# A change to a kernel

A Trainium2 kernel in raw Bass. Each change is traced through the code before it is run; then its result is given, and at the end why.

## The inputs

From the reference program:

~~~python
kernel_name = 'mk_early_fusion_embed_d1_tok_img768_r4_867a82'
~~~

The reference program's inputs, by name, type and shape:

~~~text
x: float32 [32, 3, 96, 96]
x_txt: int32 [32, 128]
L0_tok_stem_w: float32 [96, 3, 4, 4]
L0_tok_stem_b: float32 [96]
L0_tok_bn1_g: float32 [96]
L0_tok_bn1_b: float32 [96]
L0_tok_bn1_m: float32 [96]
L0_tok_bn1_v: float32 [96]
L0_tok_off_w: float32 [32, 96, 4, 4]
L0_tok_off_b: float32 [32]
L0_tok_dcn_w: float32 [192, 96, 4, 4]
L0_tok_dcn_b: float32 [192]
L0_tok_bn2_g: float32 [192]
L0_tok_bn2_b: float32 [192]
L0_tok_bn2_m: float32 [192]
L0_tok_bn2_v: float32 [192]
L0_txt_weight: float32 [50257, 192]
L0_attn_Wq: float32 [192, 192]
L0_attn_bq: float32 [192]
L0_attn_Wk: float32 [192, 192]
L0_attn_bk: float32 [192]
L0_attn_Wv: float32 [192, 192]
L0_attn_bv: float32 [192]
L0_attn_Wo: float32 [192, 192]
L0_attn_bo: float32 [192]
L0_ffn_w1: float32 [512, 192, 16]
L0_ffn_w2: float32 [192, 512, 16]
~~~

## The kernel

This version passes the check below. Parts that the changes do not touch are left out, as marked.

~~~python
from contextlib import ExitStack
import concourse.bass as bass
from concourse import mybir
ALU = mybir.AluOpType
ACT = mybir.ActivationFunctionType
F32 = mybir.dt.float32
F32R = mybir.dt.float32r
BF16 = mybir.dt.bfloat16
I32 = mybir.dt.int32
AX_X = mybir.AxisListType.X
P = 128
B = 32
D = 192
D0, D1 = 128, 64
C1 = 96
K = 4
TAPS = K * K
# ... lines 18 to 20 left out
VIS = HO * HO
TXT = 128
TOK = VIS + TXT
ROWS = TOK // 2
PAIRS = B // 2
PT = 2 * TOK
# ... lines 27 to 30 left out
PIXC = ROWC * HS
NPIXC = -(-HS // ROWC)
PADPIX = NPIXC * PIXC
LASTPIX = PIX - (NPIXC - 1) * PIXC
HEADS, DH = 12, 16
HG = HEADS // 4
# ... lines 37 to 45 left out
SPL_BIAS = (4.0 * 13.0 / 8.0 + 3.0) / 4.0 - 0.5
# ... lines 47 to 49 left out
    def __init__(self, engine, sem, base=0):
        self.engine, self.sem, self.base, self.n = engine, sem, base, 0
# ... lines 52 to 60 left out
    def sb(name, shape, dt=F32):
        return stack.enter_context(nc.sbuf_tensor(name, shape, dt))
    def ps(name, shape):
        return stack.enter_context(nc.psum_tensor(name, shape, F32))
    def sem(name):
        return stack.enter_context(nc.semaphore(name))
# ... lines 67 to 87 left out
def stem_phase(nc, patches, stem_w, vec_in, ident_in, inv, shift, hT_all, pix_scr, txt_idx, table, txt_scr):
    with ExitStack() as stack:
        sb, ps, sem = memories(nc, stack)
# ... lines 91 to 109 left out
        patch_zeroed, ones_set = sem("stem_patch_zeroed"), sem("stem_ones")
# ... lines 111 to 125 left out
        def _(sp):
# ... lines 127 to 130 left out
            sp.wait_ge(ones_set, 2)
# ... lines 132 to 170 left out
        def _(dve):
# ... lines 172 to 175 left out
            for u in range(2):
                nc.vector.memset(patch[u][KPAD:KPAD + 1, :], 1.0).then_inc(ones_set, 1)
            dve.wait_ge(vectors_in, 48)
            fold_norms(nc, dve, s, bn_pow, vec, std, inv, half, shift)
            nc.vector.tensor_scalar(w_rows[0:C1, 0:PATCH], w_rows[0:C1, 0:PATCH], inv[0:C1, 0:1], None,
                                    ALU.mult).then_inc(w_scaled, 1)
# ... lines 182 to 184 left out
            def image(t, u, first):
# ... lines 186 to 204 left out
                nc.vector.tensor_tensor(q[:, :], e[:, :], q[:, :], ALU.add).then_inc(q_done, 1)
# ... lines 206 to 211 left out
        def _(pe):
# ... lines 213 to 215 left out
            pe.wait_ge(ones_set, 2)
            def image(t, u, first):
# ... lines 218 to 224 left out
                for c in range(NPIXC):
                    last = nc.tensor.matmul(pix[0:PIXC, u, c * C1:(c + 1) * C1],
                                            x[0:KPAD + 1, c * PIXC:(c + 1) * PIXC], w[0:KPAD + 1, :],
                                            start=True, stop=True)
                last.then_inc(stem_done, 1)
# ... lines 230 to 235 left out
        def _(act):
            def image(t, u, first):
# ... lines 238 to 241 left out
                nc.scalar.activation(y, chan[0:C1, u % 2, :, 0:PIX // 2], ACT.Copy, scale=SLOPE).then_inc(scaled, 1)
# ... lines 243 to 249 left out
def offset_phase(nc, off_w, off_vec, grid, hT_all, pos_scr):
    GI = 8
    NG = B // GI
    C2 = 2 * TAPS
    with ExitStack() as stack:
        sb, ps, sem = memories(nc, stack)
# ... lines 256 to 276 left out
        def _(pe):
            pe.wait_ge(weights_in, 48)
            taps = hT_all[0:C1, :].rearrange("p (b i r j s) -> p r s b i j", b=B, i=HO, r=K, j=HO, s=K)
            for kk in range(TAPS):
                for g in range(NG):
                    last = nc.tensor.matmul(acc[g * C2:(g + 1) * C2, 0:GI * VIS], w[0:C1, kk, :],
                                            taps[:, kk // K, kk % K, g * GI:(g + 1) * GI],
                                            start=(kk == 0), stop=(kk == TAPS - 1))
            last.then_inc(conv_done, 1)
        @block.vector
        def _(dve):
            dve.wait_ge(weights_in, 48)
            dve.wait_ge(conv_done, 1)
            nc.vector.scalar_tensor_tensor(pos[:, :], acc[:, 0:GI * VIS], bias[:, 0:1], base[:, :],
                                           ALU.add, ALU.add).then_inc(pos_ready, 1)
def sample_phase(nc, pos_scr, pix_neg, pix_scr, samp_all):
    S2 = SAMPLES // 2
    with ExitStack() as stack:
        sb, ps, sem = memories(nc, stack)
# ... lines 296 to 335 left out
        def _(dve):
            def weigh(t, u, first):
                s = Step(dve, clipped, 2 * (2 * t + u))
                dve.wait_ge(dist, 2 * t + u + 1)
                s.mark(nc.vector.tensor_scalar(hx[u][0:PIXC, :], hx[u][0:PIXC, :], 1.0, 1.0, ALU.min, ALU.subtract))
                s.run(nc.vector.tensor_scalar(dy[u][0:PIXC], dy[u][0:PIXC], 1.0, 1.0, ALU.min, ALU.subtract))
                if not first:
                    dve.wait_ge(product, 2 * t + u - 1)
                nc.vector.tensor_tensor(wt[0:PIXC, u], dy[u][0:PIXC],
                                        hx[u][0:PIXC, :].rearrange("p (a n) -> p a n", a=1)
                                        .to_broadcast([PIXC, NPIXC, SAMPLES]), ALU.mult).then_inc(weights, 1)
# ... lines 347 to 352 left out
        def _(act):
# ... lines 354 to 364 left out
            def store(t, u):
                act.wait_ge(product, 2 * t + u + 1)
                nc.scalar.activation(
                    samp_all[0:C1, :, bass.ds((2 * t + u) * VIS, VIS)],
                    acc[0:C1, u, :, 0:S2].rearrange("p h (k n) -> p h k n", n=VIS), ACT.Copy).then_inc(stored, 1)
# ... lines 370 to 378 left out
        def _(pe):
            def image(t, u, first):
# ... lines 381 to 384 left out
                for half in range(2):
                    for c in range(NPIXC):
                        rows = PIXC if c < NPIXC - 1 else LASTPIX
                        last = nc.tensor.matmul(acc[0:C1, u, half, 0:S2], h[u][0:rows, c * C1:(c + 1) * C1],
                                                wt[0:rows, u, c, half * S2:(half + 1) * S2],
                                                start=(c == 0), stop=(c == NPIXC - 1))
                last.then_inc(product, 1)
# ... lines 392 to 396 left out
def deform_phase(nc, dcn_w, ident_in, inv, shift, samp_all, vis_scr):
    with ExitStack() as stack:
        sb, ps, sem = memories(nc, stack)
        w = sb("deform_weights", [P, TAPS, D])
# ... lines 401 to 403 left out
        rows = sb("deform_rows", [P, 2, D])
        spread = ps("deform_spread", [P, 512])
        tok = sb("deform_tokens", [P, VT, D])
        acc = ps("deform_acc", [P, 4, 512])
        vectors_in = sem("deform_in")
        ident_here, ones_set = sem("deform_identity_in"), sem("deform_ones_set")
# ... lines 410 to 424 left out
        def _(pool):
            pool.memset(ones[:], 1.0).then_inc(ones_set, 1)
        @block.tensor
        def _(pe):
            pe.wait_ge(ones_set, 1)
            pe.wait_ge(diag_ready, 4)
            for j in range(4):
                last = nc.tensor.matmul(spread[:, j * C1:(j + 1) * C1], ones[0:C1, :], diag[0:C1, j, :],
                                        start=True, stop=True)
            last.then_inc(spread_ready, 1)
            pe.wait_ge(vectors_in, 16)
            for t in range(VT):
                if t >= 4:
                    pe.wait_ge(step, 3 * (t - 4) + 1)
                for kk in range(TAPS):
                    last = nc.tensor.matmul(acc[:, t % 4, 0:D], samp_all[0:C1, kk, t * P:(t + 1) * P],
                                            w[0:C1, kk, :], start=(kk == 0), stop=(kk == TAPS - 1))
                last.then_inc(product, 1)
        @block.vector
        def _(dve):
            dve.wait_ge(ident_here, 16)
            for j in range(4):
                of = (inv, shift)[j // 2]
                nc.vector.tensor_scalar(diag[0:C1, j, :], ident[0:C1, 0:C1], of[0:C1, j % 2 + 1:j % 2 + 2], None,
                                        ALU.mult).then_inc(diag_ready, 1)
            dve.wait_ge(spread_ready, 1)
            nc.vector.tensor_copy(rows[:], spread[:, 0:2 * D].rearrange("p (j d) -> p j d", j=2)).then_inc(rows_ready, 1)
            dve.wait_ge(rows_ready, 1)
            s = Step(dve, step)
            for t in range(VT):
                dve.wait_ge(product, t + 1)
                y = tok[:, t, :]
                s.run(nc.vector.tensor_tensor(y, acc[:, t % 4, 0:D], rows[:, 0, :], ALU.mult))
                s.run(nc.vector.tensor_tensor(y, y, rows[:, 1, :], ALU.add))
                s.run(nc.vector.scalar_tensor_tensor(y, y, SLOPE, y, ALU.mult, ALU.max))
                dve.sem_inc(tok_ready, 1)
def layer_stats(nc, dve, s, held, x, stats, mv, ve):
# ... lines 462 to 465 left out
    for n in range(4):
        last = s.mark(nc.vector.bn_aggr(mv[0:ROWS, n, :], stats[0:ROWS, n, :]))
    s.after(last)
    s.mark(nc.vector.tensor_scalar(ve[0:ROWS, :], mv[0:ROWS, :, 1], EPS, None, ALU.add))
def layer_rest(nc, dve, s, pow_done, pow_count, x, xn, mv, ve, rstd, tmp):
    s.n = LN_VAR
    dve.wait_ge(pow_done, pow_count)
    s.run(nc.vector.tensor_tensor(tmp[0:ROWS, :], rstd[0:ROWS, :], rstd[0:ROWS, :], ALU.mult))
    s.run(nc.vector.tensor_tensor(tmp[0:ROWS, :], tmp[0:ROWS, :], ve[0:ROWS, :], ALU.mult))
    s.run(nc.vector.tensor_scalar(tmp[0:ROWS, :], tmp[0:ROWS, :], -0.5, 1.5, ALU.mult, ALU.add))
    s.run(nc.vector.tensor_tensor(rstd[0:ROWS, :], rstd[0:ROWS, :], tmp[0:ROWS, :], ALU.mult))
    for n in range(4):
        last = nc.vector.tensor_scalar(xn[0:ROWS, n, 0:D], x[0:ROWS, n, :], mv[0:ROWS, n, 0:1],
                                       rstd[0:ROWS, n:n + 1], ALU.subtract, ALU.mult)
        if n < 3:
            s.mark(last)
    return last
LN_VAR = 9
LN_STEPS = 16
def attend_phase(nc, a, vis_scr, txt_scr, h_scr, w_raw, w1_in):
    SCALE = DH ** -0.5
    SC = HG * TOK
    PIECES = 3
    WINDOW = ([(p, slice(65 + 32 * p, TOK)) for p in range(PIECES)] + [(2, slice(0, 17))],
              [(p, slice(0, min(49 + 32 * p, TOK - 65))) for p in range(PIECES)] + [(0, slice(TOK - 17, TOK))])
# ... lines 491 to 499 stand in the diff
        piece = sb("window_piece", [P, PIECES, ROWS])
        pieceb = sb("window_piece_bf16", [P, PIECES, ROWS], BF16)
        mask = sb("window_mask", [P, 2, PIECES, TOK])
        maskb = sb("window_mask_bf16", [P, 2, PIECES, TOK], BF16)
        pick = sb("attend_pick", [P, HG, ROWS])
        pickr = sb("attend_pick_r", [P, HG, ROWS], F32R)
        minus_low = sb("attend_minus_low", [P, 2])
        minus_half = sb("attend_half", [P, 4])
        ones = sb("attend_ones", [P, 32])
        x = [sb(f"attend_x{u}", [P, 4, D]) for u in range(2)]
        resid = [sb(f"attend_resid{u}", [P, 4, D]) for u in range(2)]
# ... lines 511 to 517 stand in the diff
        mx = sb("attend_max", [P, 2, 4, 32])
        mh = sb("attend_max_high", [P, TOK], F32R)
        mT = sb("attend_max_split", [P, TOK], F32R)
        prT = sb("attend_probs", [P, 2, HEADS, TOK])
        total = sb("attend_total", [P, SC])
        rec = sb("attend_rec", [P, SC])
        oT = sb("attend_oT", [P, HG, TOK])
        h2 = [sb(f"attend_h{u}", [P, 4, D]) for u in range(2)]
        sc = ps("scores_by_query", [P, 2, 512])
        tp = ps("scores_by_key", [P, 4, 512])
        xb = ps("attend_spare", [P, 2, 512])
# ... lines 529 to 534 stand in the diff
        filled = [sem(f"spare_filled{i}") for i in range(2)]
        split = sem("attend_split")
        emptied = [sem(f"spare_emptied{i}") for i in range(2)]
        by_query, by_key = sem("attend_by_query"), sem("attend_by_key")
        maxed, doubled, exped = sem("attend_maxed"), sem("attend_doubled"), sem("attend_exped")
        inverted = sem("attend_inverted")
        h_ready = sem("attend_h_ready")
# ... lines 542 to 548 stand in the diff
        START = dict(X=(0, 1), Q=(2, 3, 4), K=(5, 6, 7), V=(8, 9), MAX=10)
        SPLIT0, SPLITS = 2 * HG + 1, 2 * HG + 2
        SKIPPED = X + Q + K_ + V + (MAX[1],)
        def use(t, k):
            n = len(START["X"] + START["Q"] + START["K"] + START["V"]) // 2 + NX // 2 * t + k // 2
            if isinstance(t, int):
                n += t == 0 and k == 0
                past = SKIPPED + X[:1] if t == PAIRS else [j for j in SKIPPED if j < k] if t == PAIRS - 1 else []
                n -= sum(j % 2 == k % 2 for j in past)
            return k % 2, n
        def start(k):
            return k % 2, k // 2
        @block.sync
        def _(sp):
            for dst, src in loads:
                sp.dma_start(dst[:], src).then_inc(const_in, 16)
            vis = vis_scr.rearrange("(b v) d -> v b d", v=VIS)
            txt = txt_scr.rearrange("(b v) d -> v b d", v=TXT)
            rest = ROWS - VIS
            def load(t, u):
# ... lines 569 to 571 left out
                sp.dma_start(even[VIS:ROWS], txt[0:rest, b, :]).then_inc(x_in[u], 16)
                sp.dma_start(odd[0:ROWS], txt[rest:TXT, b, :]).then_inc(x_in[u], 16)
            def leave(t, u):
                sp.wait_ge(h_ready, 2 * t + 2)
                sp.dma_start(h_scr[bass.ds(t * PT, PT), :].rearrange("(n p) d -> p n d", p=ROWS),
# ... lines 577 to 591 left out
        def _(pool):
            pool.memset(minus_half[:, :], -0.5).then_inc(half_set, 1)
            pool.memset(mx[:], 0.0).then_inc(zeros_set, 1)
            pool.memset(ones[:], 1.0).then_inc(ones_set, 1)
            for u in range(2):
                pool.memset(va[u][:], 0.0).then_inc(zeros_set, 1)
# ... lines 598 to 604 stand in the diff
                t = 2 * tt + u
                pool.wait_ge(ln, LN_STEPS * t + LN_VAR)
                pool.tensor_tensor(rstd[0:ROWS, :], ve[0:ROWS, :], minus_half[0:ROWS, :], ALU.pow).then_inc(pow_done, 1)
                if not (isinstance(tt, int) and tt == 0):
                    pool.wait_ge(h_ready, 2 * t - 2)
                pool.tensor_tensor(resid[u][0:ROWS], x[u][0:ROWS],
                                   bo[0:ROWS, :, :].to_broadcast([ROWS, 4, D]), ALU.add).then_inc(resid_ready, 1)
# ... lines 612 to 614 left out
                for u in range(2):
                    pair(tt, u)
        @block.vector
        def _(dve):
            dve.wait_ge(const_in, CONSTS)
# ... lines 620 to 625 stand in the diff
                layer_stats(nc, dve, Step(dve, ln, LN_STEPS * (2 * tt + u)), dve_held, x[u], stats, mv, ve)
            def norm_out(tt, u, turned):
                t = 2 * tt + u
                if turned is not None:
                    bank, c = turned
                    dve.wait_ge(filled[bank], c + 1)
# ... lines 632 to 640 left out
                dve.wait_ge(maxed, 4 * a + 4)
                nc.vector.tensor_copy(mx[0:ROWS, :, :, HG:2 * HG], mx[0:ROWS, :, :, 0:HG]).then_inc(doubled, 1)
            def low(at, count, dst, high, factor):
                bank, c = at
                cols = dst.shape[-1]
# ... lines 646 to 651 stand in the diff
                low(at, count, k2[u][:, g, :], k1[u][:, g, :], -1.0)
            def low_max(at, count):
                low(at, count, mT[:], mh[:], minus_low[:, 1:2])
            def values(u, i, at):
                bank, c = at
                dve.wait_ge(filled[bank], c + 1)
                nc.vector.tensor_copy(va[u][0:ROWS, 2 * i:2 * i + 2, :, 0:DH],
                                      xb[0:ROWS, bank, 0:2 * D].rearrange("p (n h d) -> p n h d", n=2, d=DH)
                                      ).then_inc(emptied[bank], 1)
            def invert(g, at):
                bank, c = at
                dve.wait_ge(emptied[bank], c + 1)
                cols = slice(g * TOK, (g + 1) * TOK)
                nc.vector.reciprocal(rec[:, cols], total[:, cols]).then_inc(inverted, 1)
            def weigh(a, at):
                bank, c = at
                dve.wait_ge(filled[bank], c + 1)
                dve.wait_ge(inverted, HG * a + HG)
                nc.vector.tensor_tensor(oT[:], xb[:, bank, 0:SC].rearrange("p (g n) -> p g n", n=TOK),
                                        rec[:].rearrange("p (g n) -> p g n", n=TOK), ALU.mult).then_inc(emptied[bank], 1)
            def residual(u, i, at):
                bank, c = at
                dve.wait_ge(filled[bank], c + 1)
                nc.vector.tensor_tensor(h2[u][0:ROWS, 2 * i:2 * i + 2, :],
                                        xb[0:ROWS, bank, 0:2 * D].rearrange("p (n d) -> p n d", n=2),
                                        resid[u][0:ROWS, 2 * i:2 * i + 2, :], ALU.add).then_inc(emptied[bank], 1)
                dve.wait_ge(emptied[bank], c + 1)
                dve.sem_inc(h_ready, 1)
            def pair(tt, u, first=False, more=True, more2=True):
                t = 2 * tt + u
                v = 1 - u
                splits = SPLIT0 + SPLITS * t
                for i in range(2):
                    nxt = 2 * t + i + 1
                    for q in range(4):
                        if i == 0 or more:
                            maximum(nxt, q)
                        if i == 1 and more2 and q == 0:
                            norm_in(tt + 1, u)
                        if q == 1:
                            if i == 1:
                                if not (isinstance(tt, int) and tt == 0):
                                    dve.wait_ge(h_out[u], 16 * tt)
                                dve.wait_ge(resid_ready, t + 1)
                                residual(u, 0, use(t, Y[1]))
                                if more2:
# ... lines 698 to 703 stand in the diff
                                low_q(v, 1, use(t, Q[1]), splits + 2)
                            else:
                                values(v, 0, use(t, V[0]))
                    if i == 0 or more:
                        double(nxt)
                    if i == 0 and more:
                        low_q(v, 2, use(t, Q[2]), splits + 3)
                    if i == 0 or more:
                        low_max(use(t, MAX[i]), splits + (8 if i == 1 else 4 if more else 1))
                    if i == 1 and more:
                        values(v, 1, use(t, V[1]))
                    for g in range(HG):
                        invert(g, use(t, SUM[i]))
                        if i == 0 and more:
                            low_k(v, g, use(t, K_[g]), splits + 5 + g)
# ... lines 719 to 724 stand in the diff
                low_k(0, g, start(START["K"][g]), HG + g + 1)
            for i in range(2):
                values(0, i, start(START["V"][i]))
            for q in range(4):
                maximum(0, q)
            double(0)
            low_max(start(START["MAX"]), SPLIT0)
            norm_in(0, 1)
            norm_out(0, 1, start(START["X"][1]))
# ... lines 734 to 736 left out
                for u in range(2):
                    pair(tt, u)
            pair(PAIRS // 2 - 1, 0, more2=False)
            pair(PAIRS // 2 - 1, 1, more=False, more2=False)
            residual(1, 1, use(PAIRS, Y[0]))
# ... lines 742 to 752 stand in the diff
                nc.scalar.activation(dst, xb[:, bank, 0:dst.shape[-1]], ACT.Copy).then_inc(split, 1)
            def sums(at):
                bank, c = at
                act.wait_ge(filled[bank], c + 1)
                nc.scalar.activation(total[:], xb[:, bank, 0:SC], ACT.Copy).then_inc(emptied[bank], 1)
# ... lines 758 to 761 left out
            def pair(tt, u, more=True):
                t = 2 * tt + u
                v = 1 - u
                for i in range(2):
                    expo(2 * t + i, 0)
                    if i == 0 and more:
                        for j in range(2):
                            turned(j, use(t, X[j]))
                    expo(2 * t + i, 1)
                    if i == 0 and more:
                        for g in range(2):
                            high(qh[:, g, :], use(t, Q[g]))
                    if i == 0 and more:
                        high(qh[:, 2, :], use(t, Q[2]))
                    sums(use(t, SUM[i]))
                    if i == 0 or more:
                        high(mh[:], use(t, MAX[i]))
                    if i == 0 and more:
                        for g in range(HG):
                            high(k1[v][:, g, :], use(t, K_[g]))
            for i in range(2):
                turned(i, start(START["X"][i]))
            for g in range(HG):
                high(qh[:, g, :], start(START["Q"][g]))
            for g in range(HG):
                high(k1[0][:, g, :], start(START["K"][g]))
            high(mh[:], start(START["MAX"]))
            for u in range(2):
                pair(0, u)
            with act.Fori(1, PAIRS // 2 - 1) as tt:
                for u in range(2):
                    pair(tt, u)
            pair(PAIRS // 2 - 1, 0)
            pair(PAIRS // 2 - 1, 1, more=False)
# ... lines 796 to 802 stand in the diff
                if not (isinstance(c, int) and c == 0):
                    pe.wait_ge(emptied[bank], c)
                return bank
            def read(*at):
                for bank, c in at:
                    pe.wait_ge(emptied[bank], c + 1)
            def turn_x(t, i, at):
                d, rows = ((0, D0), (D0, D1))[i]
                if i == 0:
                    pe.wait_ge(xn_ready, t + 1)
                bank = claim(at)
                pe.sem_inc(pe_held, 1)
                for n in range(4):
# ... lines 816 to 833 stand in the diff
                if not (first and q == 0):
                    pe.wait_ge(maxed, 4 * a + q)
                for g in range(HG):
                    for k in (k1[u], k2[u]):
                        for j in range(2):
                            r = slice(64 * h + 32 * j, 64 * h + 32 * j + 32)
# ... lines 840 to 844 left out
            def add_mask(scores, n, tiles, stop):
                for p, cols in WINDOW[n]:
                    for row, bank in tiles:
                        r = slice(32 * row, 32 * row + 32)
                        last = nc.tensor.matmul(
                            scores[0:ROWS, bank, 0:SC].rearrange("p (g n) -> p g n", n=TOK)[:, :, cols],
                            pieceb[r, p, :],
                            maskb[r, n, p:p + 1, cols].to_broadcast([32, HG, cols.stop - cols.start]),
                            start=False, stop=(stop and (p, cols) == WINDOW[n][-1]))
                return last
            def keys_scores(a, u, i, c, most, first=False):
                if not (first and c == 0):
                    pe.wait_ge(exped, 2 * a + c)
                for g in range(HG):
                    for k in (k1[u], k2[u]):
                        for j in range(4):
                            r = slice(32 * j, 32 * j + 32)
# ... lines 862 to 868 left out
                for g in range(HG):
                    for j in range(4):
                        r = slice(32 * j, 32 * j + 32)
                        last = nc.tensor.matmul(tp[0:ROWS, j, g * TOK:(g + 1) * TOK], pickr[r, g, :], mT[r, :],
                                                start=False, stop=(g == HG - 1))
                last.then_inc(by_key, 1)
            def turn_max(a, at):
                bank = claim(at)
                pe.wait_ge(doubled, a + 1)
                for n in range(2):
                    last = nc.tensor.transpose(xb[:, bank, n * ROWS:(n + 1) * ROWS],
                                               mx[0:ROWS, n, :, :].rearrange("p j g -> p (j g)"),
                                               ident[0:ROWS, 0:ROWS])
                last.then_inc(filled[bank], 1)
            def mix(u, i, at, sums):
                bank = claim(at)
                for g in range(HG):
                    for c in range(2):
                        for j in range(4):
                            left = ones[0:ROWS, :] if sums else va[u][0:ROWS, 2 * i + c, 4 * g + j, :]
                            last = nc.tensor.matmul(xb[32 * j:32 * j + 32, bank, g * TOK:(g + 1) * TOK], left,
                                                    prT[0:ROWS, c, HG * j + g, :], start=(c == 0), stop=(c == 1))
                last.then_inc(filled[bank], 1)
            def project_out(at, mixed):
                bank = claim(at)
                read(mixed)
                for n in range(2):
                    for g in range(HG):
                        last = nc.tensor.matmul(xb[0:ROWS, bank, n * D:(n + 1) * D], oT[:, g, n * ROWS:(n + 1) * ROWS],
                                                wo[:, g, :], start=(g == 0), stop=(g == HG - 1))
                last.then_inc(filled[bank], 1)
            def pair(tt, u, first=False, more=True):
                t = 2 * tt + u
                v = 1 - u
                for i in range(2):
# ... lines 904 to 906 left out
                    for q in range(4):
                        if q == 0 and i == 1 and more:
                            read(use(t, K_[1]), use(t, K_[2]))
                        if q % 2 == 0:
                            most = use(t, MAX[0]) if i == 1 else start(START["MAX"]) if first else use(t - 1, MAX[1])
# ... lines 912 to 914 left out
                        if i == 0 and more and q == 0:
                            for j in range(2):
                                turn_x(t + 1, j, use(t, X[j]))
                        if q == 1:
                            if i == 1:
                                project_out(use(t, Y[1]), use(t, MIX[0]))
                            elif not first:
                                project_out(use(t, Y[0]), use(t - 1, MIX[1]))
                        if q == 2 and more:
# ... lines 924 to 934 stand in the diff
                        turn_max(a + 1, use(t, MAX[i]))
# ... lines 936 to 942 stand in the diff
                        read(*(start(START["V"][j]) if first else use(t - 1, V[j]) for j in range(2)))
                    mix(u, i, use(t, MIX[i]), False)
# ... lines 945 to 954 stand in the diff
            for q in range(4):
                queries_scores(0, 0, 0, q, True)
            turn_max(0, start(START["MAX"]))
            pair(0, 0, first=True)
            pair(0, 1)
# ... lines 960 to 964 left out
            project_out(use(PAIRS, Y[0]), use(PAIRS - 1, MIX[1]))
def spline_phase(nc, a, h_scr, hid_scr, out, w_raw, w1_in):
    S1 = 6
    W2X = 2 * D0
    MC = HID // P
    HALVES = 8
    RING = 4
    HALF = S1 // 2
    HC = HALF * PT
    C1_ = S1 * PT
# ... lines 975 to 977 left out
    with ExitStack() as stack:
        sb, ps, sem = memories(nc, stack)
        layer1_low = [("spline1_weights_low", [P, HALVES, HALF * HID], F32R)]
        (s_,), (w_low,) = share(nc, stack, [("spline2_s", [P, C2_], F32)], layer1_low)
        (w2,), (w_high,) = share(nc, stack, [("spline2_weights", [P, 4, 4 * CH, D], F32)],
# ... lines 983 to 991 left out
        x = sb("spline1_x", [P, 4, D])
# ... lines 993 to 995 left out
        hid = [sb(f"spline1_hid{m}", [P, PT]) for m in range(MC)]
        acc = ps("spline1_acc", [P, MC, 512])
        xT = ps("spline1_xT", [P, 2, 512])
# ... lines 999 to 1016 left out
        summed, emptied = sem("spline1_summed"), sem("spline1_emptied")
# ... lines 1018 to 1024 left out
        def _(sp):
# ... lines 1026 to 1028 left out
            def load(t):
                sp.dma_start(x[0:ROWS], h_scr[bass.ds(t * PT, PT), :].rearrange("(n p) d -> p n d", p=ROWS)
# ... lines 1031 to 1034 left out
            def leave(t):
                for m in range(MC):
                    sp.wait_ge(emptied, MC * t + m + 1)
                    sp.dma_start(hid_scr[:, m, bass.ds(t * PT, PT)], hid[m][:]).then_inc(hid_out[m], 16)
# ... lines 1039 to 1090 left out
        def _(pool):
            pool.memset(minus_half[:, :], -0.5).then_inc(half_set, 1)
            for n, v in enumerate((-6.0, -4.0, -2.0)):
# ... lines 1094 to 1098 left out
            def double(t):
                pool.wait_ge(xn_ready, t + 1)
                pool.sem_inc(pool_held, 1)
                pool.tensor_copy(xn[0:ROWS, :, D:W2X], xn[0:ROWS, :, D0:D]).then_inc(twice, 1)
# ... lines 1103 to 1108 left out
        def _(dve):
# ... lines 1110 to 1117 left out
            def weight_low(j):
                dve.wait_ge(w_high_ready, j + 1)
                nc.vector.tensor_tensor(w_low[:, j, :], w_raw[:, j, :], w_high[:, j, :].bitcast(F32),
                                        ALU.subtract).then_inc(w_low_ready, 1)
            def outer(g, u, cols):
                dve.wait_ge(a2_ready, g + 1)
                nc.vector.scalar_tensor_tensor(a_[u][:, 0:cols], t_[u][:, 0:cols], 2.0, a_[u][:, 0:cols],
                                               ALU.subtract, ALU.mult).then_inc(outer_ready, 1)
            def inner(g, u, cols):
                dve.wait_ge(b2_ready, g + 1)
                nc.vector.scalar_tensor_tensor(b_[u][:, 0:cols], t_[u][:, 0:cols], 1.0, b_[u][:, 0:cols],
                                               ALU.subtract, ALU.mult).then_inc(inner_ready, 1)
            def value(g, u, cols):
                dve.wait_ge(outer_ready, g + 1)
                dve.wait_ge(inner_ready, g + 1)
                nc.vector.tensor_tensor(b_[u][:, 0:cols], b_[u][:, 0:cols], a_[u][:, 0:cols],
                                        ALU.subtract).then_inc(v_ready, 1)
            def low1(k, u):
                dve.wait_ge(high_ready, k + 1)
                nc.vector.tensor_tensor(t_[u][:, 0:C1_].bitcast(F32R), b_[u][:, 0:C1_], a_[u][:, 0:C1_],
                                        ALU.subtract).then_inc(low_ready, 1)
            def take1(k, u, j, first):
                i, half = divmod(j, 2)
                cols = slice(half * HC, (half + 1) * HC)
# ... lines 1142 to 1145 left out
                for part, v in enumerate((a_[u], t_[u])):
                    nc.vector.scalar_tensor_tensor(f[j % RING][:, part * HC:(part + 1) * HC], n_[u][:, cols], MAGIC + i,
                                                   v[:, cols], ALU.is_equal, ALU.mult).then_inc(f_ready, 1)
            def take2(q, u, i):
# ... lines 1150 to 1152 left out
                nc.vector.scalar_tensor_tensor(f2[i][:], n_[u][:], MAGIC + i, b_[u][:], ALU.is_equal,
                                               ALU.mult).then_inc(f_ready, 1)
# ... lines 1155 to 1185 left out
            def leave(tt, q, u, early):
# ... lines 1187 to 1190 left out
                nc.vector.scalar_tensor_tensor(y[u], acc2[:, u, 0:D], 1.0 / 6.0, h[u], ALU.mult,
                                               ALU.add).then_inc(y_ready, 1)
# ... lines 1193 to 1220 left out
        def _(act):
            act.wait_ge(const_in, 48)
            act.wait_ge(fold_set, 3)
            def weight_high(j):
                act.wait_ge(w1_in, 16)
                nc.scalar.activation(w_high[:, j, :], w_raw[:, j, :], ACT.Copy).then_inc(w_high_ready, 1)
            def folds(g, src, t, cols):
# ... lines 1228 to 1230 left out
                nc.scalar.activation(t[:, 0:cols], t[:, 0:cols], ACT.Abs, bias=fold[:, 1:2]).then_inc(fold_ready, 1)
                act.wait_ge(fold_ready, 2 * g + 2)
                nc.scalar.activation(t[:, 0:cols], t[:, 0:cols], ACT.Abs, bias=fold[:, 2:3]).then_inc(t_ready, 1)
            def square_outer(g, u, cols):
                act.wait_ge(t_ready, g + 1)
                nc.scalar.activation(a_[u][:, 0:cols], t_[u][:, 0:cols], ACT.Square, bias=2.0,
                                     scale=-1.0).then_inc(a2_ready, 1)
            def square_inner(g, u, cols):
                nc.scalar.activation(b_[u][:, 0:cols], t_[u][:, 0:cols], ACT.Relu, bias=1.0,
                                     scale=-1.0).then_inc(b_ready, 1)
                act.wait_ge(b_ready, g + 1)
                nc.scalar.activation(b_[u][:, 0:cols], b_[u][:, 0:cols], ACT.Square, scale=2.0).then_inc(b2_ready, 1)
            def round_in(u, src, cols):
                nc.scalar.activation(n_[u][:, 0:cols], src[:, 0:cols], ACT.Copy, bias=MAGIC).then_inc(n_ready, 1)
            def basis1(k, u, first=False):
# ... lines 1246 to 1248 left out
                for r in range(S1):
                    nc.scalar.activation(t_[u][:, r * PT:(r + 1) * PT], xT[:, r // 4, 0:PT], ACT.Identity,
# ... lines 1251 to 1256 left out
            def high1(k, u):
                act.wait_ge(v_ready, k + 1)
                nc.scalar.activation(a_[u][:, 0:C1_].bitcast(F32R), b_[u][:, 0:C1_], ACT.Copy).then_inc(high_ready, 1)
            def position(tt, q, u, dst):
                act.wait_ge(x2_in[u], 16 * tt + 16)
                for r in range(4):
                    nc.scalar.activation(dst[:, r * HID:(r + 1) * HID].rearrange("p (c n) -> p c n", c=CH), x2[u],
# ... lines 1264 to 1275 left out
            def empty(t, first=False):
                for m in range(MC):
# ... lines 1278 to 1283 left out
                    nc.scalar.activation(hid[m][:], acc[:, m, 0:PT], ACT.Copy, scale=1.0 / 6.0).then_inc(emptied, 1)
# ... lines 1285 to 1328 left out
        def _(pe):
            def turn(t, first=False):
# ... lines 1331 to 1334 left out
                for i in range(2):
                    for n in range(4):
                        last = nc.tensor.transpose(xT[:, i, n * ROWS:(n + 1) * ROWS],
                                                   xn[0:ROWS, n, i * D0:(i + 1) * D0], ident[0:ROWS, 0:ROWS])
                last.then_inc(xT_ready, 1)
            def layer1(k, first=False, more=True):
                for j in range(HALVES):
# ... lines 1342 to 1344 left out
                    for m in range(MC):
                        if j == 0 and not first:
                            pe.wait_ge(emptied, MC * (k - 1) + m + 1)
                        for r in range(HALF):
                            start, stop = j == 0 and r == 0, j == HALVES - 1 and r == HALF - 1
                            at = r * HID + m * P
                            high, low = w_high[:, j, at:at + P], w_low[:, j, at:at + P]
                            x_high, x_low = (f[j % RING][:, part * HC + r * PT:part * HC + (r + 1) * PT]
                                              for part in range(2))
                            z = acc[:, m, 0:PT]
                            nc.tensor.matmul(z, high, x_high, start=start, stop=False)
                            nc.tensor.matmul(z, high, x_low, start=False, stop=False)
                            last = nc.tensor.matmul(z, low, x_high, start=False, stop=stop)
                        if j == HALVES - 1 and m < MC - 1:
                            last.then_inc(summed, 1)
                    last.then_inc(f_used, 1)
                    if j == 4 and more:
                        turn(k + 2)
            def layer2(q, u, first=False):
                z = acc2[:, u, 0:D]
                for i in range(4):
# ... lines 1366 to 1370 left out
                    for r in range(4 * CH):
                        last = nc.tensor.matmul(z, f2[i][:, r * P:(r + 1) * P], w2[:, i, r, :],
                                                start=(i == 0 and r == 0), stop=(i == 3 and r == 4 * CH - 1))
                    last.then_inc(f_used, 1)
# ... lines 1375 to 1388 left out
def program(nc, a, out):
    def scratch(name, *shape):
        return nc.dram_tensor(name, shape, F32, kind="Internal").ap()
    txt_scr = scratch("txt_scr", B * TXT, D)
    pos_scr = scratch("pos_scr", B, 2 * SAMPLES)
    pix_scr = scratch("pix_scr", B, PIXC, NPIXC * C1)
    vis_scr = scratch("vis_scr", B * VIS, D)
    h_scr = scratch("h_scr", ALL, D)
# ... lines 1397 to 1399 left out
        sb, ps, sem = memories(nc, stack)
# ... lines 1401 to 1406 left out
        sb = memories(nc, outer)[0]
# ... lines 1408 to 1417 left out
def layouts(i):
    import numpy as np
    f32 = np.float32
    def rep(*v):
        v = np.stack([np.asarray(x) for x in v])
        return np.broadcast_to(v[None], (P,) + v.shape)
    x = np.asarray(i["x"])
    tap = np.arange(TAPS)
    at = np.arange(HO) * K
    grid = np.zeros((TAPS, 2, HO, HO), f32)
    grid[:, 0] = at[None, :, None] + (tap // K)[:, None, None]
# ... lines 1429 to 1444 stand in the diff
    to = np.arange(32)[:, None, None] + 32 * np.arange(3)[:, None]
    wo = np.zeros((4, 32, HG, D), f32)
    wo[:, 0:DH] = w["L0_attn_Wo"].reshape(HG, 4, DH, D).transpose(1, 2, 0, 3)
    row, group = np.arange(P)[:, None], np.arange(HG)[None]
    w1 = np.asarray(i["L0_ffn_w1"]).reshape(HID, D, 4, 4).transpose(1, 2, 3, 0)
    w1t = np.empty((P, 4, 6, HID), f32)
    w1t[:, :, 0:4] = w1[0:D0]
    w1t[0:D1, :, 4:6], w1t[D1:P, :, 4:6] = w1[D0:D, :, 0:2], w1[D0:D, :, 2:4]
    w2t = np.asarray(i["L0_ffn_w2"]).reshape(D, HID // P, P, 4, 4).transpose(2, 3, 4, 1, 0).reshape(P, 4, 16, D)
    r1 = np.tile(np.array([0, 1, 2, 3, 0, 1], f32), (P, 1))
    r1[D1:P, 4:6] += 2
    norms = np.empty((C1, 3, 5), f32)
    for j, (conv, bn) in enumerate((("stem", "bn1"), ("dcn", "bn2"))):
        for n, name in enumerate((f"{conv}_b", f"{bn}_g", f"{bn}_b", f"{bn}_m", f"{bn}_v")):
            norms[:, 2 * j - j:1 + 2 * j, n] = np.asarray(i[f"L0_tok_{name}"]).reshape(1 + j, C1).T
    return {
        "w1": w1t,
        "w2": w2t,
        "spline1_bias": (SPL_BIAS - r1 / 4).astype(f32),
        "spline2_bias": np.tile((SPL_BIAS - np.arange(4) / 4).astype(f32), (P, 1)),
        "wq": biased(heads(w["L0_attn_Wq"]), heads(w["L0_attn_bq"])),
        "wk": biased(heads(w["L0_attn_Wk"]), heads(w["L0_attn_bk"])),
        "wv": biased(w["L0_attn_Wv"], w["L0_attn_bv"]),
        "wo": wo.reshape(P, HG, D),
# ... lines 1469 to 1474 stand in the diff
        "patches": x.reshape(B, 3, HS, K, HS, K).transpose(1, 3, 5, 0, 2, 4).reshape(PATCH, B, PIX),
        "stem_w": np.asarray(i["L0_tok_stem_w"]).reshape(C1, PATCH),
        "norm_vec": norms,
        "txt_idx": np.asarray(i["x_txt"]).T,
        "table": np.asarray(i["L0_txt_weight"]),
        "off_w": np.asarray(i["L0_tok_off_w"]).reshape(2 * TAPS, C1, TAPS).transpose(1, 2, 0),
        "off_bias": np.tile(np.asarray(i["L0_tok_off_b"])[:, None], (4, 1)),
        "off_grid": np.tile(grid.reshape(2 * TAPS, VIS), (4, 8)),
        "pix_neg": -np.concatenate([(p // HS)[:, None] + ROWC * np.arange(NPIXC)[None], (p % HS)[:, None]], 1).astype(f32),
        "dcn_w": np.asarray(i["L0_tok_dcn_w"]).reshape(D, C1, TAPS).transpose(1, 2, 0),
    }
def kernel(**inputs):
    import numpy as np
# ... lines 1488 to 1490 left out
    arrays = {k: np.ascontiguousarray(v) for k, v in layouts(inputs).items()}
    aps = {k: nc.dram_tensor(k, v.shape, mybir.dt.from_np(v.dtype), kind="ExternalInput").ap()
           for k, v in arrays.items()}
    out = nc.dram_tensor("out", (B, TOK, D), F32, kind="ExternalOutput").ap()
    program(nc, aps, out)
    return run_bass_kernel_spmd(nc, [arrays], core_ids=[0]).results[0]["out"]
~~~

## The check

Each version is built for the chip and then run in the instruction-level simulator with its race detector on. The run must end, and the outputs must be finite and agree with the reference within bounds. A version can fail by a data race, a semaphore race, a deadlock, NaN or inf, wrong values, a read of memory that it has not written, or a refusal by the build. The simulator fills memory that was never written with NaN and refuses most reads of bytes that still belong to an earlier tile.

## Change 1, to the kernel above

~~~diff
--- before.py
+++ after.py
@@ -491,9 +491,10 @@
     NX = 18
     with ExitStack() as stack:
         sb, ps, sem = memories(nc, stack)
-        wq = sb("attend_wq", [P, 2, HG, P])
-        wk = sb("attend_wk", [P, 2, HG, P])
-        wv = sb("attend_wv", [P, 2, D])
+        wq, wk, wv = (sb(f"attend_{k}", [P, 3, n]) for k, n in (("wq", HG * P), ("wk", HG * P), ("wv", D)))
+        wqh, wkh, wvh = (sb(f"attend_{k}_high", [P, 2, n], F32R) for k, n in (("wq", HG * P), ("wk", HG * P), ("wv", D)))
+        wql, wkl, wvl = (sb(f"attend_{k}_low", [P, 2, n], F32R) for k, n in (("wq", HG * P), ("wk", HG * P), ("wv", D)))
+        rest_low = sb("attend_rest_low", [P, 1])
         wo = sb("attend_wo", [P, HG, D])
         bo = sb("attend_bo", [P, 1, D])
         ident = sb("attend_identity", [P, P])
@@ -511,7 +512,8 @@
         xn = sb("attend_xn", [P, 4, D])
         stats, mv = sb("attend_stats", [P, 4, 6]), sb("attend_mv", [P, 4, 2])
         ve, rstd, tmp = (sb(f"attend_{k}", [P, 4]) for k in ("ve", "rstd", "tmp"))
-        xT = sb("attend_xT", [P, 2, PT])
+        xh, xl, xr, xe = (sb(f"attend_x_{k}", [P, PT], F32R) for k in ("high", "low", "rest", "rest_ones"))
+        ones_row = sb("attend_ones_row", [P, PT])
         qh = sb("attend_q_high", [P, HG, PT], F32R)
         q1, k1, k2 = ([sb(f"attend_{k}{u}", [P, HG, PT], F32R) for u in range(2)] for k in ("q1_", "k1_", "k2_"))
         va = [sb(f"attend_v{u}", [P, 4, HEADS, 32]) for u in range(2)]
@@ -529,6 +531,7 @@
         dve_held, pe_held = sem("attend_dve_held"), sem("attend_pe_held")
         const_in, consts, half_set = sem("attend_const_in"), sem("attend_consts"), sem("attend_half_set")
         zeros_set, ones_set = sem("attend_zeros"), sem("attend_ones")
+        w_high, w_low, x_high = sem("attend_w_high"), sem("attend_w_low"), sem("attend_x_high")
         x_in = [sem(f"attend_x_in{u}") for u in range(2)]
         resid_ready = sem("attend_resid_ready")
         ln, pow_done, xn_ready = sem("attend_ln"), sem("attend_pow"), sem("attend_xn_ready")
@@ -542,7 +545,8 @@
         h_out = [sem(f"attend_h_out{u}") for u in range(2)]
         block = stack.enter_context(nc.Block())
         loads = ((wq, a["wq"]), (wk, a["wk"]), (wv, a["wv"]), (wo, a["wo"]), (bo, a["bo"]), (ident, a["identity"]),
-                 (mask, a["mask"]), (piece, a["piece"]), (pick, a["pick"]), (minus_low, a["minus_low"]))
+                 (mask, a["mask"]), (piece, a["piece"]), (pick, a["pick"]), (minus_low, a["minus_low"]),
+                 (rest_low, a["rest_low"]))
         CONSTS = 16 * len(loads)
         X, Q, K_, V = (0, 1), (3, 4, 5), (8, 9, 10), (13, 16)
         Y, SUM, MAX, MIX = (2, 12), (6, 14), (7, 15), (11, 17)
@@ -598,7 +602,7 @@
             pool.wait_ge(half_set, 1)
             pool.wait_ge(zeros_set, 3)
             pool.wait_ge(ones_set, 1)
-            pool.memset(xT[D1:D1 + 1, 1, :], 1.0).then_inc(ones_set, 1)
+            pool.memset(ones_row[D1:P, :], 1.0).then_inc(ones_set, 1)
             pool.wait_ge(ones_set, 2)
             pool.wait_ge(const_in, CONSTS)
             def pair(tt, u):
@@ -620,6 +624,14 @@
             nc.vector.tensor_copy(pieceb[:], piece[:]).then_inc(consts, 1)
             nc.vector.tensor_copy(maskb[:], mask[:]).then_inc(consts, 1)
             nc.vector.tensor_copy(pickr[:], pick[:]).then_inc(consts, 1)
+            dve.wait_ge(ones_set, 2)
+            nc.vector.tensor_copy(xe[D1:P, :], ones_row[D1:P, :]).then_inc(consts, 1)
+            for n, (raw, high, low_) in enumerate(((wq, wqh, wql), (wk, wkh, wkl), (wv, wvh, wvl))):
+                dve.wait_ge(w_high, 2 * n + 2)
+                nc.vector.tensor_tensor(low_[:, 0, :], raw[:, 0, :], high[:, 0, :].bitcast(F32),
+                                        ALU.subtract).then_inc(w_low, 1)
+                nc.vector.scalar_tensor_tensor(low_[:, 1, :], low_[:, 1, :].bitcast(F32), rest_low[:, 0:1], raw[:, 2, :],
+                                               ALU.mult, ALU.add).then_inc(w_low, 1)
             dve.wait_ge(zeros_set, 3)
             def norm_in(tt, u):
                 dve.wait_ge(x_in[u], 48 * tt + 48)
@@ -646,6 +658,13 @@
                 dve.wait_ge(split, count)
                 nc.vector.scalar_tensor_tensor(dst, high.bitcast(F32), factor, xb[:, bank, 0:cols], ALU.mult,
                                                ALU.add).then_inc(emptied[bank], 1)
+            def low_x(t, i, at):
+                bank, c = at
+                dve.wait_ge(x_high, 3 * t + (1, 3)[i])
+                dst, high = ((xl, xh), (xr, xr))[i]
+                rows, to = ((slice(0, D0), slice(0, D0)), (slice(0, D1), slice(D1, P)))[i]
+                nc.vector.tensor_tensor(dst[to, :], xb[rows, bank, 0:PT], high[rows, :].bitcast(F32),
+                                        ALU.subtract).then_inc(emptied[bank], 1)
             def low_q(u, g, at, count):
                 low(at, count, q1[u][:, g, :], qh[:, g, :], minus_low[:, 0:1])
             def low_k(u, g, at, count):
@@ -698,6 +717,9 @@
                                     norm_out(tt + 1, u, use(t, X[1]))
                             elif not first:
                                 residual(v, 1, use(t, Y[0]))
+                        if q == 1 and i == 0 and more:
+                            for j in range(2):
+                                low_x(t + 1, j, use(t, X[j]))
                         if q == 2 and more:
                             if i == 0:
                                 low_q(v, 0, use(t, Q[0]), splits + 1)
@@ -719,6 +741,8 @@
                     weigh(2 * t + i, use(t, MIX[i]))
             norm_in(0, 0)
             norm_out(0, 0, None)
+            for j in range(2):
+                low_x(0, j, start(START["X"][j]))
             for g in range(HG):
                 low_q(0, g, start(START["Q"][g]), g + 1)
             for g in range(HG):
@@ -742,11 +766,15 @@
         @block.scalar
         def _(act):
             act.wait_ge(const_in, CONSTS)
+            for raw, high_, low_ in ((wq, wqh, wql), (wk, wkh, wkl), (wv, wvh, wvl)):
+                nc.scalar.activation(high_[:], raw[:, 0:2, :], ACT.Copy).then_inc(w_high, 1)
+                nc.scalar.activation(low_[:, 1, :], raw[:, 2, :], ACT.Copy).then_inc(w_high, 1)
             def turned(i, at):
                 bank, c = at
                 rows = (D0, D1)[i]
                 act.wait_ge(filled[bank], c + 1)
-                nc.scalar.activation(xT[0:rows, i, :], xb[0:rows, bank, 0:PT], ACT.Copy).then_inc(emptied[bank], 1)
+                for dst in ((xh,), (xr, xe))[i]:
+                    nc.scalar.activation(dst[0:rows, :], xb[0:rows, bank, 0:PT], ACT.Copy).then_inc(x_high, 1)
             def high(dst, at):
                 bank, c = at
                 act.wait_ge(filled[bank], c + 1)
@@ -796,7 +824,7 @@
         @block.tensor
         def _(pe):
             pe.wait_ge(const_in, CONSTS)
-            pe.wait_ge(consts, 3)
+            pe.wait_ge(consts, 4)
             pe.wait_ge(ones_set, 2)
             def claim(at):
                 bank, c = at
@@ -816,18 +844,25 @@
                     last = nc.tensor.transpose(xb[0:rows, bank, n * ROWS:(n + 1) * ROWS],
                                                xn[0:ROWS, n, d:d + rows], ident[0:ROWS, 0:ROWS])
                 last.then_inc(filled[bank], 1)
-            def project(w, g, at):
+            def project(high, low, g, at):
                 bank = claim(at)
-                nc.tensor.matmul(xb[:, bank, 0:PT], w[0:D0, 0, g, :], xT[0:D0, 0, :], start=True, stop=False)
-                nc.tensor.matmul(xb[:, bank, 0:PT], w[0:D1 + 1, 1, g, :], xT[0:D1 + 1, 1, :],
-                                 start=False, stop=True).then_inc(filled[bank], 1)
+                y, c = xb[:, bank, 0:PT], slice(g * P, (g + 1) * P)
+                nc.tensor.matmul(y, high[:, 0, c], xh[:], start=True, stop=False)
+                nc.tensor.matmul(y, high[:, 0, c], xl[:], start=False, stop=False)
+                nc.tensor.matmul(y, low[:, 0, c], xh[:], start=False, stop=False)
+                nc.tensor.matmul(y, high[:, 1, c], xr[:], start=False, stop=False)
+                nc.tensor.matmul(y, low[0:D1 + 2, 1, c], xe[0:D1 + 2, :], start=False,
+                                 stop=True).then_inc(filled[bank], 1)
             def values(i, at):
                 bank = claim(at)
                 for n in range(2):
                     cols = slice((2 * i + n) * ROWS, (2 * i + n + 1) * ROWS)
                     y = xb[0:ROWS, bank, n * D:(n + 1) * D]
-                    nc.tensor.matmul(y, xT[0:D0, 0, cols], wv[0:D0, 0, :], start=True, stop=False)
-                    last = nc.tensor.matmul(y, xT[0:D1 + 1, 1, cols], wv[0:D1 + 1, 1, :], start=False, stop=True)
+                    nc.tensor.matmul(y, xh[:, cols], wvh[:, 0, :], start=True, stop=False)
+                    nc.tensor.matmul(y, xh[:, cols], wvl[:, 0, :], start=False, stop=False)
+                    nc.tensor.matmul(y, xl[:, cols], wvh[:, 0, :], start=False, stop=False)
+                    nc.tensor.matmul(y, xr[:, cols], wvh[:, 1, :], start=False, stop=False)
+                    last = nc.tensor.matmul(y, xe[0:D1 + 2, cols], wvl[0:D1 + 2, 1, :], start=False, stop=True)
                 last.then_inc(filled[bank], 1)
             def queries_scores(a, u, i, q, first=False):
                 n, h = divmod(q, 2)
@@ -924,11 +959,11 @@
                             if i == 0:
                                 read(use(t, X[0]), use(t, X[1]))
                                 for g in range(2):
-                                    project(wq, g, use(t, Q[g]))
+                                    project(wqh, wql, g, use(t, Q[g]))
                             else:
                                 values(0, use(t, V[0]))
                     if i == 0 and more:
-                        project(wq, 2, use(t, Q[2]))
+                        project(wqh, wql, 2, use(t, Q[2]))
                     pe.wait_ge(exped, 2 * a + 2)
                     mix(u, i, use(t, SUM[i]), True)
                     if nxt:
@@ -936,7 +971,7 @@
                     if more:
                         if i == 0:
                             for g in range(HG):
-                                project(wk, g, use(t, K_[g]))
+                                project(wkh, wkl, g, use(t, K_[g]))
                         else:
                             values(1, use(t, V[1]))
                     if i == 0:
@@ -945,10 +980,13 @@
             for j in range(2):
                 turn_x(0, j, start(START["X"][j]))
             read(*(start(START["X"][j]) for j in range(2)))
+            pe.wait_ge(w_low, 2)
             for g in range(HG):
-                project(wq, g, start(START["Q"][g]))
+                project(wqh, wql, g, start(START["Q"][g]))
+            pe.wait_ge(w_low, 4)
             for g in range(HG):
-                project(wk, g, start(START["K"][g]))
+                project(wkh, wkl, g, start(START["K"][g]))
+            pe.wait_ge(w_low, 6)
             for i in range(2):
                 values(i, start(START["V"][i]))
             read(start(START["K"][1]), start(START["K"][2]))
@@ -1429,16 +1467,16 @@
     grid[:, 1] = at[None, None, :] + (tap % K)[:, None, None]
     p = np.arange(PIXC)
     def chunks(w):
-        r = np.zeros((P, 2) + w.shape[1:], w.dtype)
-        r[:, 0], r[0:D1, 1] = w[0:D0], w[D0:D]
+        r = np.zeros((P, 3) + w.shape[1:], w.dtype)
+        r[:, 0], r[0:D1, 1], r[D1:P, 1], r[0:D1, 2] = w[0:D0], w[D0:D], w[D0:D], w[D0:D]
         return r
     def heads(w):
         w = w.reshape(w.shape[:-1] + (HG, 4, DH))
         return np.concatenate([w, w], -1).reshape(w.shape[:-3] + (HG, P))
     def biased(w, b):
         r = chunks(w)
-        r[D1, 1] = b
-        return r
+        r[D1:D1 + 2, 2] = b
+        return r.reshape(P, 3, -1)
     w = {k: np.asarray(v) for k, v in i.items() if k.startswith("L0_attn")}
     at = np.arange(32)[:, None, None, None] + ROWS * np.arange(2)[:, None, None] + 32 * np.arange(3)[:, None]
     dist = np.abs(at - np.arange(TOK)) * (at - ROWS * np.arange(2)[:, None, None] < ROWS)
@@ -1469,6 +1507,7 @@
         "bo": rep(w["L0_attn_bo"]),
         "pick": np.tile(-((row % 32 == group) | (row % 32 == HG + group)).astype(f32)[..., None], (1, 1, ROWS)),
         "minus_low": -np.concatenate([row % 32 >= DH, (row % 32 >= HG) & (row % 32 < 2 * HG)], 1).astype(f32),
+        "rest_low": -(np.arange(P)[:, None] != D1).astype(f32),
         "identity": np.eye(P, dtype=f32),
         "mask": np.tile(np.where(dist <= 64, 0.0, NEG).astype(f32), (4, 1, 1, 1)),
         "piece": np.tile((to == np.arange(ROWS)).astype(f32), (4, 1, 1)),
~~~

### Trace

1. The hunks in order, all in attend_phase except the last two:
- `wq, wk, wv` become three-slot fp32 tensors; F32R `_high` and `_low` pairs and `rest_low` [P,1] are added.
- `xT` is replaced by F32R `xh, xl, xr, xe` [P,PT] and fp32 `ones_row`.
- Semaphores `w_high, w_low, x_high` are added; `rest_low` joins `loads`.
- Pool sets `ones_row[D1:P]`. VectorE fills `xe[D1:P]` (consts goes to 4) and the low weights.
- VectorE gains `low_x`, called after norm_out(0,0) and in `pair` at i=0, q=1; it increments `emptied[bank]`.
- ScalarE splits the weights; `turned` now increments `x_high` and no longer `emptied[bank]`.
- TensorE: `consts` wait of 4, five-matmul `project` and `values`, `w_low` waits.
- Host: `chunks`, `biased` and `rest_low` arrays.

2. Weight setup. ScalarE increments `w_high` twice per weight (2, 4, 6), and VectorE waits `2 * n + 2`. The second VectorE op reads `low_[:, 1, :]`, which ScalarE wrote before that count. TensorE waits `w_low` 2, 4, 6 before wq, wk, wv are used. Every slot read is covered: high 0 and 1, low 0 and 1. Closed by `pe.wait_ge(w_low, 2)` and its two companions.

3. Does the bias arithmetic hold? Host slot 2 holds w[D0:D] in rows 0:64 and b in rows 64 and 65. `rest_low` is 0 at row 64 and -1 elsewhere, so row 64 gives rounded b, row 65 gives b minus rounded b, and rows 0:64 give the low part. `xe[64:66]` is ones. Slot 1 repeats w[D0:D] in rows 64:128, which matches `xr` with its high part below and its low part above. The sum is right.

4. Who fills `xe[D1:P]`? VectorE does, after `ones_set` 2, with `consts` as the fourth increment, and TensorE waits `consts` 4. Pool's second `ones_set` increment depends only on its own memsets. No cycle is found there.

5. Operand legality. The fp32r matmuls have both operands in F32R tensors, written by ScalarE or VectorE as F32R. `low_x` takes one PSUM input and one SBUF input, both starting at partition 0, and its output starts at 0 or 64. Output widths are PT and D, within one bank by the unchanged `xb` slices. The growth is modest: the printed SC of 3*TOK must fit a 512-word bank, which limits TOK to 170 and each new [P,PT] tensor to under 1.4 KiB. The new weight slots add about 19 KiB, and the attention tensors come to roughly 130 KiB plus the prefetched spline weights. No space refusal is apparent.

6. Semaphore counts for x. `turned(0)` gives 3t+1 and `turned(1)` gives 3t+3. `low_x` waits `3 * t + (1, 3)[i]`. So ScalarE's reads of the bank are complete before VectorE reads it and increments `emptied`. The overwrite of `xh` in the next trip follows `filled` from `turn_x`, which TensorE issues after the last projections. The Trainium skill says MATMULs complete in program order. No race.

7. Bank handover. `claim` waits `emptied[bank]` >= c, where c is the use number. Formerly ScalarE freed the X banks; now only `low_x` does, on VectorE's in-order queue. Question: can VectorE block on something that needs the X bank freed before it reaches `low_x`?

8. Numbers. START has 11 uses, k = 0 to 10, so bank 0 holds six (n = 0 to 5). `use(0, 0)` is bank 0 with n = 5 + 0 + 1 = 6. For t = 0, Y[0]=2 is skipped, and k = 4, 6, ..., 16 give 7 to 13. `use(1, X[0])` is (0, 5 + 9 = 14) and `use(1, Y[0])` is (0, 15).

9. First trips. At start, VectorE runs `norm_out(0, 0, None)` and then `low_x(0, j, ...)`; TensorE's transposes need only xn, so this moves. In pair(0,0), `first=True`, so `residual(v, 1, use(t, Y[0]))` is skipped. VectorE reaches `low_x(1, j, use(0, X[j]))` after `maximum(nxt, 1)`. TensorE has done `turn_x` at q = 0, and no project_out sits at q = 1 of i = 0. This pair advances.

10. pair(0,1), t = 1, i = 0. TensorE at q = 0 runs `turn_x(2, 0, use(1, X[0]))`: it claims (0, 14) with `emptied[0]` >= 14 and raises `filled[0]` to 15. X[1] fills bank 1 similarly. ScalarE's `turned` copies both and raises only `x_high`. At q = 1 TensorE runs `project_out(use(1, Y[0]), ...)`, whose first act is `claim((0, 15))`, that is `pe.wait_ge(emptied[bank], c)` with 15. `emptied[0]` is 14; the fifteenth increment belongs to X[0] and comes only from `low_x(2, 0, (0, 14))`.

11. VectorE in the same trip, q = 1, i = 0: `elif not first: residual(v, 1, use(t, Y[0]))` comes first and begins `dve.wait_ge(filled[bank], c + 1)`, that is `filled[0]` >= 16. Only TensorE's `last.then_inc(filled[bank], 1)` in that same `project_out` supplies 16. The new `if q == 1 and i == 0 and more:` block with `low_x` stands after it.

12. Could another increment of `emptied[0]` break the cycle? Each use frees its bank once. Every bank-0 use after Y[0] needs a TensorE fill that is queued behind the blocked claim, and ScalarE's `turned` no longer increments it. Nothing breaks it. VectorE waits for TensorE's Y[0] fill, and TensorE waits for VectorE's X[0] release.

13. Remaining place: the last pair has `more=False`, so `low_x` and `turn_x` are both absent, consistently. It is never reached.

14. Weighing: values, races, setup and space show no fault. The cycle in steps 10 and 11 rests on printed lines, does not depend on timing, and is met in the second pair before any output leaves. The forecast is a deadlock at pair(0,1), between `project_out(use(1, Y[0]))` and `residual(..., use(1, Y[0]))`.

Verdict before the run: it deadlocks (chance of passing: 3 in 100).

### Result

The version deadlocked.

~~~text
DeadlockException: Deadlock detected!
simulate(): machine quiescent with 19 timeline(s) still parked — deadlock:
  core 0 I-15195: parked on SemWait { wait: SyncWait { sync_type: semaphore, id: 181, ant_name: Some("attend_h_ready"), wait_mode: sem_ge_reg, wait_value: None, wait_reg: Some("SP_tmp_1502") }, receive_overhead_ns: 0 }
  core 0 I-1590: parked on SemWait { wait: SyncWait { sync_type: semaphore, id: 181, ant_name: Some("attend_h_ready"), wait_mode: sem_ge_reg, wait_value: None, wait_reg: Some("Pool_tmp_1587") }, receive_overhead_ns: 35 }
  core 0 I-1809: parked on SemWait { wait: SyncWait { sync_type: semaphore, id: 170, ant_name: Some("spare_filled0"), wait_mode: sem_ge_imm, wait_value: Some(16), wait_reg: None }, receive_overhead_ns: 7 }
  core 0 I-2488: parked on SemWait { wait: SyncWait { sync_type: semaphore, id: 176, ant_name: Some("attend_by_key"), wait_mode: sem_ge_imm, wait_value: Some(6), wait_reg: None }, receive_overhead_ns: 8 }
[cut]
~~~

## Trying a fix

Steps 10 to 12 found this cycle. The message's wait for `spare_filled0` at 16 is the residual wait of step 11; the claim of step 10 falls in the cut part. The wait for `attend_by_key` at 6 and the `attend_h_ready` waits likely stand downstream of the cycle.

~~~diff
--- before.py
+++ after.py
@@ -708,4 +708,7 @@
                         if i == 1 and more2 and q == 0:
                             norm_in(tt + 1, u)
+                        if q == 1 and i == 0 and more:
+                            for j in range(2):
+                                low_x(t + 1, j, use(t, X[j]))
                         if q == 1:
                             if i == 1:
@@ -718,7 +721,4 @@
                             elif not first:
                                 residual(v, 1, use(t, Y[0]))
-                        if q == 1 and i == 0 and more:
-                            for j in range(2):
-                                low_x(t + 1, j, use(t, X[j]))
                         if q == 2 and more:
                             if i == 0:
~~~

VectorE now frees both X banks before it waits for Y[0], in the order in which TensorE uses bank 0. The `low_x` waits need only `turned`, whose fills TensorE issues before `project_out`. No count changes and no space is added. The left-out order of score matmuls within a step, or a later race or value fault that the deadlock hid, remains the risk, and it looks small. Chance of passing: 88 in 100.

The patched version passed the check.

The run confirms that releasing the X banks ahead of the `residual` wait removes the deadlock, and that no race or wrong value hid behind it in this check; the patched version was not run on a chip. The patch cures the fault and keeps the whole change. It gives up one order on VectorE's queue: `residual` of Y[0] now stands behind both `low_x` calls and their `x_high` waits. For this cycle only the release of `X[0]` had to move: TensorE first waits for the release of `X[1]` at q = 2, after the `project_out` at q = 1.

## Why change 1 failed

The deciding rule comes from the code: a wait needs an increment that does not stand behind it on a queue that the wait blocks. Before the change, ScalarE's `turned` released the X banks, so VectorE's wait in `residual` could not hold that release back. A chip would hang too; the Trainium skill's page "Debugging Trainium Hangs" names an unsatisfiable set of semaphore waits as a cause.

The trace in hindsight. The forecast was right, and steps 10 and 11 decided it; both hold. The counts in step 8 recompute. The "roughly 130 KiB" in step 5 was an estimate; the run reached the simulator, so the build did not refuse the space. The patched version keeps the weight split, the `x_high` counts and the `consts` wait of 4, so the doubts closed in steps 2 to 6 did not fail the check there.

To carry over. When a change moves the release of a shared buffer, here a PSUM bank, to another engine, put the new release ahead of that engine's wait for the buffer's next fill, and check it in the first trip that contains both, not only in the one that skips the later user.
